# A change to a kernel

A Trainium2 kernel in raw Bass. Each change is traced through the code before it is run; then its result is given, and at the end why.

## The inputs

From the reference program:

~~~python
kernel_name = 'mk_lm_tower_d1_tok_ids512_r4_4382d6'
~~~

The reference program's inputs, by name, type and shape:

~~~text
x: int32 [2, 1024]
L0_tok_emb_weight: float32 [125, 128]
L0_tok_conv_weight: float32 [128, 1, 2]
L0_attn_w_qkv: float32 [1536, 128]
L0_attn_u_qkv: float32 [128]
L0_attn_sigma_qkv: float32 []
L0_attn_w_out: float32 [128, 512]
L0_attn_b_out: float32 [128]
L0_attn_u_out: float32 [512]
L0_attn_sigma_out: float32 []
L0_attn_temperature: float32 []
L0_ffn_controller: float32 [128, 16, 4]
L0_ffn_f1: float32 [128, 16, 4, 32]
L0_ffn_f2: float32 [16, 4, 32, 128]
~~~

## The kernel

This version passes the check below. Parts that the changes do not touch are left out, as marked.

~~~python
import numpy as np
from contextlib import ExitStack
import concourse.bass as bass
from concourse import mybir
F32 = mybir.dt.float32
F32R = mybir.dt.float32r
BF16 = mybir.dt.bfloat16
I32 = mybir.dt.int32
# ... lines 9 to 15 stand in the diff
H, DH = 8, 64
NT = SEQ // P
TILES = B * NT
# ... lines 19 to 22 left out
CW = 2 * P
HALF = SEQ // 2
GROUP = 16
ES = 64
F = 32
PAIRS = B * SEQ // (2 * GROUP)
GROUPS = 2 * PAIRS
PPT = PAIRS // TILES
NK = ES * F // P
QMAX = 127.0
ROUND = 12582912.0
NEG = -3.0e38
# ... lines 35 to 41 stand in the diff
            return ctx.enter_context(nc.sbuf_tensor(name, shape, dt))
        def sem(name):
# ... lines 44 to 49 stand in the diff
        ones = sb("ones", [P, P])
# ... lines 51 to 54 left out
        emb_sb = sb("emb_sb", [P, D])
        conv_sb = sb("conv_sb", [P, 2, D])
        quant = sb("quant", [P, 3 * D])
        table = sb("table", [P, 2, D])
        qs = sb("qs", [P, 8])
        wv_sb = sb("wv_sb", [P, H * DH])
        wo_sb = sb("wo_sb", [P, H // 2, D])
# ... lines 62 to 67 stand in the diff
        x2 = sb("x2", [P, TILES, D])
        x2t = sb("x2t", [P, B * SEQ])
        xt = sb("xt", [P, SEQ])
# ... lines 71 to 73 left out
        q_st = sb("q_st", [P, 2, SEQ], F32R)
        k_hi = sb("k_hi", [P, 2, SEQ], F32R)
        k_lo = sb("k_lo", [P, 2, SEQ], F32R)
        v_all = sb("v_all", [P, NT, H, P], F32R)
        v_slot = sb("v_slot", [P, 2, NT, P], F32R)
# ... lines 79 to 84 left out
        arena = sb("arena", [P, 8 * SEQ])
# ... lines 86 to 90 left out
        one_hot = [probs_flat[:, 2 * SEQ * b:2 * SEQ * b + SEQ + 1] for b in range(B)]
        x2_flat = x2[:, :, :].rearrange("p t d -> p (t d)")
        tok_sb = [x2_flat[:, SEQ * b:SEQ * (b + 1)].bitcast(I32) for b in range(B)]
# ... lines 94 to 104 stand in the diff
        o_pair = arena[:, 6 * SEQ:8 * SEQ].rearrange("p (s n) -> p s n", s=2)
        inter_p = arena[:, :].rearrange("p (j d) -> p j d", d=D)
        v_flat = v_all[:, :, :, :].rearrange("p t h c -> p (t h c)").bitcast(F32)
# ... lines 108 to 114 left out
        logits = arena[:, 0:SEQ]
        wait_passed = sem("wait_passed")
# ... lines 117 to 124 stand in the diff
        setup_pe = sem("setup_pe")
        setup_act = sem("setup_act")
        setup_pool = sem("setup_pool")
        one_hot_ready = sem("one_hot_ready")
        h_mm = sem("h_mm")
        h_ready = sem("h_ready")
# ... lines 131 to 137 left out
        xt_done = sem("xt_done")
# ... lines 139 to 144 stand in the diff
        work_mm = sem("work_mm")
        work_hi = sem("work_hi")
        work_read = sem("work_read")
# ... lines 148 to 183 left out
        N_CONST = 14
        def wait_apart(engine, semaphore, value):
            engine.wait_ge(semaphore, value)
            engine.sem_inc(wait_passed, 1)
# ... lines 188 to 194 stand in the diff
        LAST = {**SUM, (1, 3): "t0", (1, 5): "t1", (1, 7): "l0"}
        PAIR_WORK = [FIRST, MID, MID, SWITCH, AGAIN, MID, MID, LAST, {}]
# ... lines 197 to 207 stand in the diff
        def transposes_bank(t, a, drain):
            return 2 * (t - 1) + a if drain and t > 0 else TRANS + a
        def int_bank(c, q):
            return 4 * ((c + 1) % 2) + q
        def int_parts(c, q):
            experts = inter_t.rearrange("p j (u e) -> p e j u", u=2)
            return (experts[:, 16 * c + q:16 * c + 16:4, :, :],
# ... lines 215 to 221 stand in the diff
                self.index = p + i
                self.step0 = 2 * SPH * p + 2 * SPH * i
                self.chunk0 = 2 * CPH * p + 2 * CPH * i
                self.head_pair = p + i % 4
# ... lines 226 to 232 stand in the diff
                return self.use(*next(x for x in self.work if self.work[x] == kind))
            def high(self, k, t):
# ... lines 235 to 245 left out
        def _(pool):
# ... lines 247 to 267 left out
            pool.wait_ge(const_ready, count[0])
            const(pool.affine_select(out=quad[:, :], in_=quad[:, :], compare_op=ALU.is_ge, fill=0.0,
# ... lines 270 to 282 stand in the diff
                pool.tensor_tensor(rstd[:, tiles], rstd[:, tiles], powers[:, 0:tiles.stop - tiles.start], ALU.pow
# ... lines 284 to 286 left out
            pool.wait_ge(setup_dve, SETUP_RATIO)
            pool.tensor_tensor(norm_sb[:, 26:28], norm_sb[:, 24:26], powers[:, 2 * NT:2 * NT + 2],
                               ALU.pow).then_inc(setup_pool, 1)
            def add_bias(b):
# ... lines 291 to 298 stand in the diff
                pool.wait_ge(x2_done, 4 * j + 4)
                pool.tensor_copy(quarter(x2_hi, j), x2[:, 4 * j:4 * j + 4, :]).then_inc(x2_hi_done, 1)
# ... lines 301 to 317 left out
            def divide(pair):
                for k in range(2):
                    for t in range(SPH):
# ... lines 321 to 328 left out
                        if k == 1 and t < 2 and pair.i > 0:
# ... lines 330 to 332 left out
                            half = slice(t * HALF, (t + 1) * HALF)
                            pool.tensor_tensor(o_pair[:, 0, half], o_pair[:, 0, half], o_pair[:, 1, half],
                                               ALU.add).then_inc(o_summed, 1)
                        if (k, t) == (1, 4) and pair.i == 7:
                            pool.wait_ge(scores_ready, B * SPB - SPH)
# ... lines 338 to 343 stand in the diff
            pool.wait_ge(work_mm, Pair(7).use_of("l0"))
# ... lines 345 to 354 left out
        def _(sp):
            sp.dma_start(emb_sb[0:VOCAB, :], emb).then_inc(tables_loaded, 16)
# ... lines 357 to 363 stand in the diff
                             ).then_inc(w_loaded, 16)
            def head_part(k, which):
                rows = slice(DH * k, DH * (k + 1))
                for part in range(2):
                    half = slice(DH * part, DH * (part + 1))
                    for dst, w, low in ((q_st, 0, part), (k_hi, 1, 0), (k_lo, 1, 1)):
                        if w == which:
                            sp.dma_start(dst[half, k, :].bitcast(F32), pair_qk[rows, w, low, :]
                                         ).then_inc(qk_loaded[k], 16)
            def head_qk(k):
                head_part(k, 0)
                head_part(k, 1)
# ... lines 376 to 398 stand in the diff
                    sp.dma_start(o_pair[side, part, :], o_slot[DH * part:DH * (part + 1), k, :]
                                 ).then_inc(o_moved[k], 16)
# ... lines 401 to 415 stand in the diff
                    wait_apart(sp, work_mm, pair.use_of("k1"))
                    weights(pair.head_pair + 2)
                    wait_apart(sp, qk_split, 4 * pair.index + 4)
                    wait_apart(sp, scores_ready, pair.step0 + SPH)
# ... lines 420 to 433 left out
        def _(pe):
            def embed(c):
                b, bank = c // 2, c if c < 2 else WORK
                for t in range(4 * (c % 2), 4 * (c % 2) + 4):
                    dst = ps[:, bank, (t % 4) * P:(t % 4 + 1) * P]
                    pe.matmul(dst, one_hot[b][:, t * P:(t + 1) * P], table[:, 0, :], start=True, stop=False)
# ... lines 440 to 460 stand in the diff
                if t % 4 == 3:
# ... lines 462 to 492 stand in the diff
                own = t // 4
                for c in (1 - own, own):
                    bank = ps[:, SCORES + 2 * (t % 2) + c, :]
                    q = q_st[:, k, t * P:(t + 1) * P]
                    half = slice(c * HALF, (c + 1) * HALF)
# ... lines 498 to 502 left out
            def transposes(n, t, a, bank, begins):
# ... lines 504 to 508 left out
                for q in range(4):
                    col = (4 * a + q) * P
# ... lines 511 to 522 stand in the diff
                        ins = pe.matmul(ps[:, PV_BANK, 0:CW], v_slot[:, slot, jt, :], src[:, c_local % 2, jt, :],
                                        start=jt == 0 and src is pt_hi, stop=jt == NT - 1 and src is pt_lo)
                if quarter == 3:
                    ins.then_inc(pv_done, 1)
            def lagging(pair, k, t, drain=False):
                n = pair.step0 + k * SPH + t
                fresh = pair.i == 0 and k == 0
                tr = not (fresh and t < T_LAG) and not (drain and t >= T_LAG)
                late = t - PV_LAG - (t % 2 == 0)
                pv = not (fresh and late < 0) and not (drain and late >= 0)
# ... lines 533 to 550 stand in the diff
                    ins = pe.matmul(ps[u * ES:(u + 1) * ES, bank, :], ctrl_sb[:, :],
                                    x2_pairs[:, b * PAIRS // 2:(b + 1) * PAIRS // 2, u, :], start=True, stop=True)
                return ins
            def project_output(src, weights, c, bank):
                for j in range(4):
                    tile = 4 * c + j
                    ins = pe.matmul(ps[:, bank, j * P:(j + 1) * P], src[:, tile * P:(tile + 1) * P], weights,
                                    start=True, stop=True)
                return ins
            def work(pair, k, t):
# ... lines 561 to 578 stand in the diff
                    if kind[0] == "x":
                        pe.wait_ge(xhat_done, 2 * NT)
# ... lines 581 to 677 left out
            for i in range(TILES):
# ... lines 679 to 683 left out
                for j in range(PPT):
                    ins = pe.matmul(ps[32 * j:32 * (j + 1), i % 4, 0:D], perm[:, PPT * i + j, :],
                                    inter_p[:, PPT * i + j, :], start=True, stop=True, tile_position=(0, 32 * j))
# ... lines 687 to 718 stand in the diff
                if which == 0:
                    return act.activation(dst, ps[:, WORK, :], ACT.Copy, scale=q_scale)
                return act.activation(dst, ps[:, WORK, :], ACT.Copy)
# ... lines 722 to 744 stand in the diff
                    high_values(int(kind[1]), WORK).then_inc(work_hi, 1)
                elif kind[0] == "e":
                    tiles = slice(4 * int(kind[1]), 4 * int(kind[1]) + 4)
                    act.activation(h_sb[:, tiles, :], ps[:, WORK, :].rearrange("p (t d) -> p t d", d=D),
                                   ACT.Relu).then_inc(h_ready, 1)
# ... lines 750 to 781 left out
            def exponentials(pair, k, t):
                n = pair.step0 + k * SPH + t
                act.wait_ge(max_done, n + 1)
                if not (pair.i == 0 and k == 0 and t < 4):
                    act.wait_ge(pt_ready, 2 * n - 6)
                act.activation(probs[:, t % 4, :].rearrange("p (a c) -> p a c", a=2),
                               ps[:, SCORES + 2 * (t % 2):SCORES + 2 * (t % 2) + 2, :], ACT.Exp,
                               bias=neg_max[:, t % 4:t % 4 + 1],
                               accum_out=row_sum[:, t % 4:t % 4 + 1]).then_inc(exp_done, 1)
            def pair_steps(pair):
# ... lines 792 to 800 stand in the diff
                    act.wait_ge(taken_mm, i + 1)
                    act.activation(taken[:, :, 8 * i:8 * i + 8].rearrange("p e g -> p g e"),
                                   ps[:, TAKEN + i % 4, :].rearrange("p (g e) -> p g e", e=ES),
                                   ACT.Copy).then_inc(taken_done, 1)
# ... lines 805 to 811 stand in the diff
                               ).then_inc(x2t_done, 1)
# ... lines 813 to 828 left out
        def _(dve):
            count = [0]
            def link(ins):
                count[0] += 1
                ins.then_inc(setup_dve, 1)
                dve.wait_ge(setup_dve, count[0])
            link(dve.memset(qs[:, :], 0.0))
# ... lines 836 to 857 stand in the diff
                dve.memset(one_hot[b][:, 0:1], 0.0).then_inc(one_hot_ready, 1)
# ... lines 859 to 870 stand in the diff
                first, end = NORMS[g]
                for t in range(first, end):
                    dve.wait_ge(stat_done, TILES_BEFORE[g] + t - first + 1)
                    ins = dve.bn_aggr(mv[:, t, :], stats[:, t, :])
                ins.then_inc(setup_norm, 1)
                dve.wait_ge(setup_norm, g + 1)
                dve.tensor_scalar(rstd[:, first:end], mv[:, first:end, 1], EPS, None, ALU.add).then_inc(aggr_done, 1)
            def normalise_tile(t, dst, done):
                dve.tensor_scalar(dst, h_sb[:, t, :], mv[:, t, 0:1], rstd[:, t:t + 1],
                                  ALU.subtract, ALU.mult).then_inc(done, 1)
            for g in range(2):
                dve.wait_ge(h_ready, g + 1)
# ... lines 883 to 930 stand in the diff
            def break_ties(b, bank):
                return dve.tensor_tensor(of_batch(logit, b), ps[:, bank, :].rearrange("p (j t) -> p j t", t=GROUP),
                                         tie[:, :].unsqueeze(1).broadcast_to([P, PAIRS // 2, GROUP]), ALU.add)
            def largest(b):
                dve.tensor_reduce(of_batch(group_max, b), of_batch(logit, b), AXX, ALU.max).then_inc(choose, 1)
# ... lines 936 to 973 left out
            def work(pair, k, t):
# ... lines 975 to 977 left out
                if kind[0] == "s":
                    dve.wait_ge(work_mm, pair.use(k, t))
# ... lines 980 to 990 stand in the diff
                fresh = pair.i == 0 and k == 0
                if (fresh and t < T_LAG) or (drain and t >= T_LAG):
# ... lines 993 to 1005 left out
            def maxima(pair, k, t):
                n = pair.step0 + k * SPH + t
                dve.wait_ge(scores_ready, n + 1)
                dve.tensor_reduce(neg_max[:, t % 4:t % 4 + 1],
                                  ps[:, SCORES + 2 * (t % 2):SCORES + 2 * (t % 2) + 2, :].rearrange(
                                      "p a c -> p (a c)"), AXX, ALU.max, negate=True).then_inc(max_done, 1)
            def pair_steps(pair):
                for k in range(2):
                    for t in range(SPH):
                        maxima(pair, k, t)
# ... lines 1016 to 1021 stand in the diff
                        if pair.i == 0:
# ... lines 1023 to 1066 left out
                    dve.tensor_copy(*int_parts(c, q)).then_inc(int_right, 1)
# ... lines 1068 to 1076 stand in the diff
    import concourse.bacc as bacc
    from concourse.bass_utils import run_bass_kernel_spmd
    a = {k: np.asarray(v) for k, v in inputs.items()}
# ... lines 1080 to 1098 stand in the diff
        "b_out": a["L0_attn_b_out"].reshape(1, D),
        "controller": a["L0_ffn_controller"].reshape(D, ES),
# ... lines 1101 to 1113 left out
~~~

## The check

Each version is built for the chip and then run in the instruction-level simulator with its race detector on. The run must end, and the outputs must be finite and agree with the reference within bounds. A version can fail by a data race, a semaphore race, a deadlock, NaN or inf, wrong values, a read of memory that it has not written, or a refusal by the build. The simulator fills memory that was never written with NaN and refuses most reads of bytes that still belong to an earlier tile.

## Change 1, to the kernel above

~~~diff
--- before.py
+++ after.py
@@ -9,7 +9,6 @@
 ALU = mybir.AluOpType
 ACT = mybir.ActivationFunctionType
 AXX = mybir.AxisListType.X
-MAX_OVER_PARTITIONS = bass.bass_isa.ReduceOp.max
 P = 128
 B, SEQ, D = 2, 1024, 128
 VOCAB = 125
@@ -35,7 +34,7 @@
 EPS = 1e-5
 TIE = 1e-6 / (GROUP - 1)
 T_LAG, PV_LAG = 3, 5
-def layer_kernel(nc, tok, emb, conv, w_pairs, wv, wqkv_rows, u_qkv, wo_pairs, wo_twice, wo_rows, u_out,
+def layer_kernel(nc, tok, emb, conv, w_pairs, w_twice, wv, wqkv_rows, u_cols, wo_pairs, wo_twice, wo_rows,
                  sigma_qkv, sigma_out, temperature, b_out, controller, f1, f2, out):
     with ExitStack() as ctx:
         def sb(name, shape, dt=F32):
@@ -44,6 +43,7 @@
             return ctx.enter_context(nc.semaphore(name))
         ps = ctx.enter_context(nc.psum_tensor("ps", [P, 8, 512], F32))
         SCORES, TRANS, PV_BANK, WORK = 0, 4, 6, 7
+        top, v_ps, u2_ps, square_ps = ps[:, 2, 0:VOCAB], ps[:, 3, 0:13], ps[:, WORK, 0:5], ps[:, 3, 0:4]
         ident = sb("ident", [P, P])
         ident_b = sb("ident_b", [P, P], BF16)
         neg_diag = sb("neg_diag", [P, P], BF16)
@@ -62,6 +62,7 @@
         wo_last = sb("wo_last", [P, 2, D])
         sig = sb("sig", [P, 3])
         norm_sb = sb("norm_sb", [P, 32])
+        u_sb = sb("u_sb", [P, 1 + H // 2])
         w_slot = sb("w_slot", [P, 2, P])
         b_sb = sb("b_sb", [P, D])
         h_sb = sb("h_sb", [P, TILES, D])
@@ -94,11 +95,10 @@
         hidden = probs_flat[:, 0:2 * SEQ].rearrange("p (k g) -> p k g", g=GROUPS)
         result = probs_flat[:, 2 * SEQ:4 * SEQ].rearrange("p (t d) -> p t d", d=D)
         perm = x2t[:, :].rearrange("p (j t) -> p j t", t=2 * GROUP)
-        wu_sb = arena[:, 0:12 * P].rearrange("p (t d) -> p t d", d=D)
+        wt_sb = arena[:, 0:8 * P].rearrange("p (i w c) -> p i w c", w=2, c=P)
         wr_sb = arena[:, 12 * P:24 * P].rearrange("p (t d) -> p t d", d=D)
         wor_sb = arena[:, 24 * P:24 * P + H * DH]
-        wou_sb = arena[:, 28 * P:28 * P + H * DH]
-        uo_row, u_row = xt[:, 0:H * DH], xt[:, H * DH:H * DH + D]
+        twice_sb = arena[:, 28 * P:32 * P].rearrange("p (w k c) -> p w k c", w=2, k=2)
         x_hat = [arena[:, 4 * SEQ:5 * SEQ].rearrange("p (t d) -> p t d", d=D), x2[:, NT:TILES, :]]
         pair_qk = arena[:, 0:4 * SEQ].rearrange("p (w l n) -> p w l n", w=2, l=2)
         o_slot = arena[:, 4 * SEQ:6 * SEQ].rearrange("p (s n) -> p s n", s=2)
@@ -117,8 +117,11 @@
         const_ready = sem("const_ready")
         tok_loaded = [sem(f"tok_loaded{b}") for b in range(B)]
         tables_loaded = sem("tables_loaded")
-        wqkv_loaded = sem("wqkv_loaded")
-        wout_loaded = sem("wout_loaded")
+        wt_loaded = sem("wt_loaded")
+        proj_loaded = sem("proj_loaded")
+        twice_loaded = sem("twice_loaded")
+        rows_loaded = sem("rows_loaded")
+        sig_loaded = sem("sig_loaded")
         attn_loaded = sem("attn_loaded")
         ffn_loaded = sem("ffn_loaded")
         setup_dve = sem("setup_dve")
@@ -139,6 +142,9 @@
         v_mm = sem("v_mm")
         v_hi_done = sem("v_hi_done")
         v_lo_done = sem("v_lo_done")
+        first_mm = sem("first_mm")
+        first_hi = sem("first_hi")
+        first_lo = sem("first_lo")
         w_loaded = sem("w_loaded")
         qk_loaded = [sem(f"qk_loaded{i}") for i in range(2)]
         vs_loaded = [sem(f"vs_loaded{i}") for i in range(2)]
@@ -188,7 +194,8 @@
         SUM = {(1, 2): "s0", (1, 4): "s1"}
         QK = {(0, 3): "q0", (0, 5): "q1", (0, 7): "k0", (1, 1): "k1"}
         MID = {**QK, **SUM}
-        FIRST = {(0, 0): "e2", (0, 1): "e3", **QK}
+        FIRST = {(0, 0): "e2", (0, 1): "e3", (0, 4): "dk0", (0, 5): "dk1", (0, 6): "dq0", (0, 7): "dq1",
+                 (1, 1): "q0", (1, 2): "q1", (1, 3): "k0", (1, 4): "k1"}
         SWITCH = {(0, 0): "x0", (0, 1): "x1", (0, 2): "q0", (0, 3): "q1", (0, 5): "k0", (0, 7): "k1",
                   (1, 0): "v0", (1, 1): "v1", (1, 3): "v2", (1, 5): "v3", (1, 6): "v4", (1, 7): "v5", **SUM}
         AGAIN = {(0, 0): "v6", (0, 1): "v7", **MID}
@@ -197,11 +204,11 @@
         def order(work):
             return sorted(work)
         def highs(work):
-            return [x for x in order(work) if work[x][0] == "v"]
+            return [x for x in order(work) if work[x][0] in "dv"]
         def splits(work):
             return [x for x in order(work) if work[x][0] in "qk"]
-        USES = [4 + sum(len(w) for w in PAIR_WORK[:i]) for i in range(9)]
-        HIGHS = [4 + sum(len(highs(w)) for w in PAIR_WORK[:i]) for i in range(9)]
+        USES = [sum(len(w) for w in PAIR_WORK[:i]) for i in range(9)]
+        HIGHS = [sum(len(highs(w)) for w in PAIR_WORK[:i]) for i in range(9)]
         NORMS = [(0, 4), (4, 8), (8, 16), (0, 8), (8, 12), (12, 16)]
         TILES_BEFORE = [sum(b - a for a, b in NORMS[:g]) for g in range(len(NORMS))]
         LAST_OUTPUTS = [(0, 0, WORK), (0, 1, TRANS), (1, 0, TRANS + 1), (1, 1, WORK)]
@@ -215,7 +222,8 @@
                     ps[:, int_bank(c, q), :].rearrange("p (k j u) -> p k j u", k=4, u=2))
         CHOICES = (0, 1, PV_BANK, WORK)
         TAKEN = 2
-        SETUP_QK = {"k0": WORK, "k1": 0, "q0": 1, "q1": 2}
+        FIRST_HEAD = {"dk0": WORK, "dk1": TRANS, "dq0": 2, "dq1": TRANS + 1}
+        FIRST_VALUES = [PV_BANK, TRANS, TRANS + 1, PV_BANK, TRANS, TRANS + 1, PV_BANK, WORK]
         class Pair:
             def __init__(self, i, p=0):
                 self.work, self.b, self.i = PAIR_WORK[i], i // 4, i
@@ -226,7 +234,7 @@
                 self.head = 2 * p + 2 * (i % 4)
                 self.uses = len(MID) * p + USES[i]
                 self.highs = HIGHS[i]
-                self.slot_loads = 16 * p + 16 * (i + 1)
+                self.slot_loads = 16 * p + 16 * i
             def use(self, k, t):
                 return self.uses + order(self.work).index((k, t)) + 1
             def use_of(self, kind):
@@ -270,13 +278,6 @@
                                      base=31, pattern=[[32, 4]], channel_multiplier=-1))
             const(pool.tensor_scalar(tie[:, :], tie[:, :], TIE, 1.0, ALU.mult, ALU.mult))
             assert count[0] == N_CONST
-            pool.wait_ge(setup_dve, 3)
-            pool.partition_all_reduce(qs[:, 1:2], qs[:, 0:1], P, MAX_OVER_PARTITIONS).then_inc(setup_pool, 1)
-            pool.wait_ge(wqkv_loaded, 32)
-            pool.tensor_tensor(wu_sb, wr_sb, u_row.unsqueeze(1).broadcast_to([P, 12, D]), ALU.mult
-                               ).then_inc(setup_pool, 1)
-            pool.wait_ge(wout_loaded, 16 * 5)
-            pool.tensor_tensor(wou_sb, wor_sb, uo_row, ALU.mult).then_inc(setup_pool, 1)
             def deviations(g):
                 tiles = slice(*NORMS[g])
                 pool.wait_ge(aggr_done, g + 1)
@@ -291,8 +292,6 @@
                 pool.wait_ge(xhat_done, NT * (b + 1))
                 pool.tensor_tensor(h_sb[:, b * NT:(b + 1) * NT, :], h_sb[:, b * NT:(b + 1) * NT, :],
                                    b_sb[:, :].unsqueeze(1).broadcast_to([P, NT, D]), ALU.add).then_inc(bias_added, 1)
-            pool.wait_ge(attn_loaded, 64)
-            add_bias(0)
             def quarter(parts, j):
                 return parts[j // 2][:, 4 * (j % 2):4 * (j % 2) + 4, :]
             def token_high(j):
@@ -338,6 +337,9 @@
                             token_high(0)
                         if (k, t) == (1, 5) and pair.i == 7:
                             token_high(1)
+                        if (k, t) == (1, 5) and pair.i == 0:
+                            pool.wait_ge(attn_loaded, 32)
+                            add_bias(0)
                         if (k, t) == (1, 7) and pair.i == 0:
                             add_bias(1)
             run_pairs(pool, divide)
@@ -357,7 +359,7 @@
             sp.dma_start(conv_sb[0:VOCAB, :, :].rearrange("p k d -> p (k d)"),
                          conv.rearrange("(o k) d -> o (k d)", o=1).partition_broadcast(VOCAB)
                          ).then_inc(tables_loaded, 16)
-            for b in range(B):
+            def tokens(b):
                 sp.dma_start(tok_sb[b], tok[b:b + 1, :].partition_broadcast(P)).then_inc(tok_loaded[b], 16)
             def weights(index):
                 sp.dma_start(w_slot[:, :, :].rearrange("p w c -> p (w c)"), w_pairs[index, :, :]
@@ -376,23 +378,20 @@
             def head_v(h, k):
                 sp.dma_start(v_slot[:, k, :, :].bitcast(F32), v_all[:, :, h, :].bitcast(F32)
                              ).then_inc(vs_loaded[k], 16)
-            sp.dma_start(uo_row, u_out.partition_broadcast(P)).then_inc(wout_loaded, 16)
-            sp.dma_start(wor_sb, wo_rows).then_inc(wout_loaded, 16)
-            weights(0)
-            sp.dma_start(wv_sb[:, :], wv).then_inc(attn_loaded, 16)
+            tokens(0)
+            sp.dma_start(u_sb[:, :], u_cols).then_inc(wt_loaded, 16)
+            sp.dma_start(wt_sb.rearrange("p i w c -> p i (w c)"), w_pairs[0:H // 2].rearrange("i d c -> d i c")
+                         ).then_inc(wt_loaded, 16)
+            sp.dma_start(wv_sb[:, :], wv).then_inc(proj_loaded, 16)
+            sp.dma_start(wo_sb[:, :, :], wo_pairs).then_inc(proj_loaded, 16)
+            sp.dma_start(twice_sb.rearrange("p w k c -> p (w k c)"), w_twice).then_inc(twice_loaded, 16)
+            tokens(1)
+            weights(1)
             sp.dma_start(b_sb[:, :], b_out.partition_broadcast(P)).then_inc(attn_loaded, 16)
-            sp.dma_start(wo_sb[:, :, :], wo_pairs).then_inc(attn_loaded, 16)
             sp.dma_start(wo_last[:, :, :], wo_twice).then_inc(attn_loaded, 16)
             sp.dma_start(ctrl_sb[:, :], controller).then_inc(ffn_loaded, 16)
             sp.dma_start(f1_sb[:, :], f1).then_inc(ffn_loaded, 16)
             sp.dma_start(f2_sb[:, :, :], f2).then_inc(ffn_loaded, 16)
-            sp.wait_ge(work_read, 2)
-            head_part(0, 1)
-            sp.wait_ge(work_read, 4)
-            head_part(0, 0)
-            weights(1)
-            sp.wait_ge(v_lo_done, NT)
-            head_v(0, 0)
             def move_output(k):
                 side = slice(DH * k, DH * (k + 1))
                 for part in range(2):
@@ -401,15 +400,14 @@
             def pair_loads(pair):
                 if pair.i > 0:
                     wait_apart(sp, scores_ready, pair.step0)
-                head_qk(1)
+                    head_qk(1)
                 if pair.i == 4:
                     wait_apart(sp, work_read, pair.use_of("v7"))
                     wait_apart(sp, pv_done, pair.chunk0 - CPH)
                     head_v(0, 0)
                 if pair.i > 0:
                     wait_apart(sp, pv_done, pair.chunk0)
-                head_v(pair.head + 1, 1)
-                if pair.i > 0:
+                    head_v(pair.head + 1, 1)
                     wait_apart(sp, o_done, pair.chunk0)
                     move_output(1)
                 if pair.i < 7:
@@ -440,21 +438,31 @@
                     ins = pe.matmul(dst, one_hot[b][:, 1 + t * P:1 + (t + 1) * P], table[:, 1, :],
                                     start=False, stop=True)
                 return ins
+            pe.wait_ge(const_ready, N_CONST)
+            pe.wait_ge(setup_dve, SETUP_DIAG)
+            pe.matmul(top, ones[0:VOCAB, :], quant[0:VOCAB, 0:VOCAB], start=True, stop=True).then_inc(setup_pe, 1)
+            pe.wait_ge(wt_loaded, 32)
+            for t in range(12):
+                if t == 8:
+                    pe.wait_ge(proj_loaded, 32)
+                rows = wt_sb[:, t % 4, t // 4, :] if t < 8 else wv_sb[:, (t - 8) * P:(t - 7) * P]
+                pe.matmul(v_ps[:, t:t + 1], rows, u_sb[:, 0:1], start=True, stop=True)
+            for j in range(H // 2):
+                last = pe.matmul(v_ps[:, 12:13], wo_sb[:, j, :], u_sb[:, 1 + j:2 + j], start=j == 0,
+                                 stop=j == H // 2 - 1)
+            last.then_inc(setup_pe, 1)
             pe.wait_ge(setup_dve, SETUP_TABLES)
             pe.wait_ge(one_hot_ready, 2)
             embed(0).then_inc(h_mm, 1)
             embed(1).then_inc(h_mm, 1)
-            pe.wait_ge(setup_dve, SETUP_VECTORS)
+            pe.wait_ge(rows_loaded, 32)
+            pe.wait_ge(setup_act, 2)
             for t in range(12):
-                last = pe.matmul(ps[:, 6, 0:1], wr_sb[:, t, :], norm_sb[:, t:t + 1],
-                                 start=t == 0, stop=t == 11)
-            last.then_inc(setup_pe, 1)
+                pe.matmul(u2_ps[:, 0:1], wr_sb[:, t, :], norm_sb[:, t:t + 1], start=t == 0, stop=t == 11)
             for t in range(4):
-                last = pe.matmul(ps[:, 7, t:t + 1], wor_sb[:, t * P:(t + 1) * P], norm_sb[:, 12:13],
+                last = pe.matmul(u2_ps[:, 1 + t:2 + t], wor_sb[:, t * P:(t + 1) * P], norm_sb[:, 12:13],
                                  start=True, stop=True)
             last.then_inc(setup_pe, 1)
-            pe.wait_ge(setup_act, 3)
-            pe.wait_ge(const_ready, N_CONST)
             for t in range(NT):
                 pe.wait_ge(xhat_done, t + 1)
                 ins = pe.transpose(ps[:, 5 + t // 4, (t % 4) * P:(t % 4 + 1) * P], x_hat[0][:, t, :], ident[:, :])
@@ -462,31 +470,38 @@
                     ins.then_inc(xt_mm, 1)
             def project_values(t, bank):
                 return pe.matmul(ps[:, bank, :], xt[:, t * P:(t + 1) * P], wv_sb[:, :], start=True, stop=True)
-            def project_qk(kind, bank=WORK):
+            def project_qk(kind):
                 which, c = "qk".index(kind[0]), int(kind[1])
-                return pe.matmul(ps[:, bank, :], w_slot[:, which, :], xt[:, c * HALF:(c + 1) * HALF],
+                return pe.matmul(ps[:, WORK, :], w_slot[:, which, :], xt[:, c * HALF:(c + 1) * HALF],
                                  start=True, stop=True)
-            pe.wait_ge(h_ready, 2)
-            pe.wait_ge(w_loaded, 16)
-            for kind in SETUP_QK:
-                pe.wait_ge(xt_done, int(kind[1]) + 1)
-                project_qk(kind, SETUP_QK[kind]).then_inc(work_mm, 1)
-                if kind == "k0":
+            def project_twice(kind, k, bank):
+                which, c = "qk".index(kind[1]), int(kind[2])
+                return pe.matmul(ps[:, bank, :], twice_sb[:, which, k, :], xt[:, c * HALF:(c + 1) * HALF], start=True, stop=True)
+            pe.wait_ge(twice_loaded, 16)
+            for kind, bank in FIRST_HEAD.items():
+                pe.wait_ge(xt_done, int(kind[2]) + 1)
+                project_twice(kind, 0, bank).then_inc(first_mm, 1)
+                if kind == "dk0":
                     pe.wait_ge(setup_dve, SETUP_SQUARES)
-                    pe.matmul(ps[:, 4, 0:4], ones[:, :], norm_sb[:, 18:22], start=True, stop=True
+                    pe.matmul(square_ps, ones[:, :], norm_sb[:, 18:22], start=True, stop=True
                               ).then_inc(setup_pe, 1)
-            pe.wait_ge(attn_loaded, 64)
-            pe.wait_ge(setup_dve, SETUP_RATIO)
-            for t in range(NT):
-                if t == 3:
-                    pe.wait_ge(work_read, 1)
-                if t >= 4:
-                    pe.wait_ge(v_lo_done, t - 3)
-                project_values(t, 4 + t % 4).then_inc(v_mm, 1)
-            pe.wait_ge(work_read, 4)
+            def first_values(t):
+                for i in (2 * t, 2 * t + 1):
+                    if i == 2:
+                        pe.wait_ge(first_lo, 4)
+                    if i >= 3:
+                        pe.wait_ge(v_lo_done, 2 * min(i - 2, 4))
+                    if i == 7:
+                        pe.wait_ge(work_read, 2)
+                    project_values(i, FIRST_VALUES[i]).then_inc(v_mm, 1)
             def scores(pair, k, t):
                 n = pair.step0 + k * SPH + t
-                if t == 0:
+                if pair.i == 0:
+                    if k == 0 and t == 0:
+                        pe.wait_ge(first_lo, 3)
+                    if k == 1 and t in (0, 4):
+                        pe.wait_ge(work_read, pair.use_of("dq1" if t else "dq0"))
+                elif t == 0:
                     pe.wait_ge(qk_loaded[k], 6 * pair.slot_loads)
                 if not (pair.i == 0 and k == 0 and t < 2):
                     pe.wait_ge(exp_done, n - 1)
@@ -511,12 +526,14 @@
                     ins = pe.transpose(ps[:, bank, q * P:(q + 1) * P],
                                        probs[:, (t - T_LAG) % 4, col:col + P], ident[:, :])
                 ins.then_inc(pt_ready, 1)
-            def values(chunk, c_local, slot, slot_loads, quarter, begins):
+            def values(chunk, c_local, slot, slot_loads, quarter, begins, direct):
                 if quarter == 0:
                     pe.wait_ge(lo_done, 4 * chunk + 4)
                     if not begins:
                         pe.wait_ge(o_done, chunk)
-                    if c_local == 0:
+                    if begins:
+                        pe.wait_ge(v_lo_done, 2 * NT)
+                    if c_local == 0 and not direct:
                         pe.wait_ge(vs_loaded[slot], slot_loads)
                 for jt in (2 * quarter, 2 * quarter + 1):
                     for src in (pt_hi, pt_lo):
@@ -533,18 +550,19 @@
                 c_local = late // 2 % CPH
                 chunk = pair.chunk0 + k * CPH + late // 2
                 slot = k if late >= 0 else 1 - k
-                loads = pair.slot_loads - (16 if k == 0 and late < 0 else 0)
                 if fresh and t == T_LAG:
-                    pe.wait_ge(v_lo_done, NT)
+                    pe.wait_ge(v_lo_done, 12)
                 for half in range(2):
                     if tr:
                         transposes(n, t, half, transposes_bank(t, half, drain),
                                    (fresh and t == T_LAG) or (drain and t > 0))
+                if fresh and t < 4:
+                    first_values(t)
                 work(pair, k, t)
                 for half in range(2):
                     if pv:
-                        values(chunk, c_local, slot, loads, half + (2 if t % 2 == 0 else 0),
-                               fresh and t == PV_LAG)
+                        values(chunk, c_local, slot, pair.slot_loads, half + (2 if t % 2 == 0 else 0),
+                               fresh and t == PV_LAG, pair.i == 0 and (k, late) >= (0, 0))
             def expert_logits(b, bank):
                 x2_pairs = x2t[:, :].rearrange("p (j u t) -> p j u t", u=2, t=GROUP)
                 for u in range(2):
@@ -561,18 +579,21 @@
                 kind = pair.work.get((k, t))
                 if not kind:
                     return
-                pe.wait_ge(work_read, pair.use(k, t) - 1)
+                if kind != "e2":
+                    pe.wait_ge(work_read, pair.use(k, t) - 1)
                 if kind == "q0":
-                    pe.wait_ge(w_loaded, 16 * (pair.index + 2))
+                    pe.wait_ge(w_loaded, 16 * (pair.index + 1))
                 if kind in ("q0", "q1") and pair.i == 3:
                     pe.wait_ge(xt_done, 2 + int(kind[1]) + 1)
                 if kind[0] in "qk":
                     ins = project_qk(kind)
+                elif kind[0] == "d":
+                    pe.wait_ge(v_lo_done, 2 * NT)
+                    ins = project_twice(kind, 1, WORK)
                 elif kind[0] == "v":
                     ins = project_values(int(kind[1]), WORK)
                 elif kind[0] == "e":
                     pe.wait_ge(one_hot_ready, 2 * B)
-                    pe.wait_ge(v_lo_done, NT)
                     ins = embed(int(kind[1]))
                 elif kind[0] in "xt":
                     c = int(kind[1])
@@ -687,32 +708,32 @@
                 ins.then_inc(res_mm, 1)
         @block.scalar
         def _(act):
-            act.dma_start(u_row, u_qkv.partition_broadcast(P)).then_inc(wqkv_loaded, 16)
-            act.dma_start(wr_sb, wqkv_rows).then_inc(wqkv_loaded, 16)
             for i, x in enumerate((sigma_qkv, sigma_out, temperature)):
-                act.dma_start(sig[:, i:i + 1], x.partition_broadcast(P)).then_inc(wout_loaded, 16)
+                act.dma_start(sig[:, i:i + 1], x.partition_broadcast(P)).then_inc(sig_loaded, 16)
+            act.wait_ge(tok_loaded[0], 16)
+            act.dma_start(wr_sb, wqkv_rows).then_inc(rows_loaded, 16)
+            act.dma_start(wor_sb, wo_rows).then_inc(rows_loaded, 16)
             def embedded(c):
                 act.wait_ge(h_mm, c + 1)
                 act.activation(h_sb[:, 4 * c:4 * c + 4, :], ps[:, c, :].rearrange("p (t d) -> p t d", d=D),
                                ACT.Relu).then_inc(h_ready, 1)
-            act.wait_ge(wout_loaded, 16 * 5)
+            act.wait_ge(sig_loaded, 48)
             act.activation(norm_sb[:, 28:29], sig[:, 2:3], ACT.Exp).then_inc(setup_act, 1)
+            act.wait_ge(setup_pe, 2)
+            act.activation(norm_sb[:, 0:13], v_ps, ACT.Copy).then_inc(setup_act, 1)
             embedded(0)
             embedded(1)
-            act.wait_ge(setup_pe, 1)
-            act.activation(norm_sb[:, 13:14], ps[:, 6, 0:1], ACT.Copy).then_inc(setup_act, 1)
-            act.wait_ge(setup_pe, 2)
-            act.activation(norm_sb[:, 14:18], ps[:, 7, 0:4], ACT.Copy).then_inc(setup_act, 1)
+            act.wait_ge(setup_pe, 3)
+            act.activation(norm_sb[:, 13:18], u2_ps, ACT.Copy).then_inc(setup_act, 1)
             for c in range(2):
                 act.wait_ge(xt_mm, c + 1)
                 act.activation(xt[:, c * HALF:(c + 1) * HALF], ps[:, 5 + c, :], ACT.Copy).then_inc(xt_done, 1)
             q_scale, v_scale = norm_sb[:, 31:32], norm_sb[:, 29:30]
-            def high_qk(kind, bank):
-                which, c = "qk".index(kind[0]), int(kind[1])
-                dst = pair_qk[:, which, 0, c * HALF:(c + 1) * HALF].bitcast(F32R)
-                if which == 0:
-                    return act.activation(dst, ps[:, bank, :], ACT.Copy, scale=q_scale)
-                return act.activation(dst, ps[:, bank, :], ACT.Copy)
+            def high_twice(kind, k, bank):
+                half = slice(int(kind[2]) * HALF, (int(kind[2]) + 1) * HALF)
+                if kind[1] == "q":
+                    return act.activation(q_st[:, k, half], ps[:, bank, :], ACT.Copy, scale=q_scale)
+                return act.activation(k_hi[:, k, half], ps[:, bank, :], ACT.Copy)
             def whole_qk(kind):
                 which, c = "qk".index(kind[0]), int(kind[1])
                 dst = pair_qk[:, which, 1, c * HALF:(c + 1) * HALF]
@@ -722,23 +743,30 @@
             def high_values(t, bank):
                 return act.activation(v_all[:, t, :, 0:DH], ps[:, bank, :].rearrange("p (h c) -> p h c", c=DH),
                                       ACT.Copy, scale=v_scale)
-            for j, kind in enumerate(SETUP_QK):
-                act.wait_ge(work_mm, j + 1)
-                if kind == "q0":
+            for j, (kind, bank) in enumerate(FIRST_HEAD.items()):
+                act.wait_ge(first_mm, j + 1)
+                if kind == "dq0":
                     act.wait_ge(setup_dve, SETUP_SCALES)
-                high_qk(kind, SETUP_QK[kind]).then_inc(work_hi, 1)
-            for t in range(NT):
-                act.wait_ge(v_mm, t + 1)
-                high_values(t, 4 + t % 4).then_inc(v_hi_done, 1)
+                high_twice(kind, 0, bank).then_inc(first_hi, 1)
+            def first_values(t):
+                for i in (2 * t, 2 * t + 1):
+                    act.wait_ge(v_mm, i + 1)
+                    bank = ps[:, FIRST_VALUES[i], :].rearrange("p (h c) -> p h c", c=DH)
+                    act.activation(v_slot[:, 0:2, i, 0:DH], bank[:, 0:2, :], ACT.Copy, scale=v_scale
+                                   ).then_inc(v_hi_done, 1)
+                    act.activation(v_all[:, i, 2:H, 0:DH], bank[:, 2:H, :], ACT.Copy, scale=v_scale
+                                   ).then_inc(v_hi_done, 1)
             def work(pair, k, t):
                 kind = pair.work.get((k, t))
                 if not kind or kind[0] in "sl":
                     return
                 act.wait_ge(work_mm, pair.use(k, t))
                 if kind[0] in "qk":
-                    if kind == "q0":
+                    if kind == "q0" and pair.i > 0:
                         act.wait_ge(qk_loaded[1], 6 * pair.slot_loads)
                     whole_qk(kind).then_inc(work_read, 1)
+                elif kind[0] == "d":
+                    high_twice(kind, 1, WORK).then_inc(work_hi, 1)
                 elif kind[0] == "v":
                     if kind == "v0":
                         act.wait_ge(vs_loaded[1], pair.slot_loads)
@@ -792,9 +820,14 @@
                 for k in range(2):
                     for t in range(SPH):
                         lagging(pair, k, t)
+                        first = pair.i == 0 and k == 0 and t < 4
+                        if first:
+                            first_values(t)
+                            exponentials(pair, k, t)
                         work(pair, k, t)
                         output(pair, k, t)
-                        exponentials(pair, k, t)
+                        if not first:
+                            exponentials(pair, k, t)
             run_pairs(act, pair_steps)
             def take(tiles):
                 for i in tiles:
@@ -805,7 +838,7 @@
             for t in range(PV_LAG):
                 lagging(Pair(8), 0, t, drain=True)
                 output(Pair(8), 0, t, drain=True)
-            act.wait_ge(vs_loaded[1], 16 * 8)
+            act.wait_ge(vs_loaded[1], 16 * 7)
             for c in range(2):
                 act.wait_ge(x2t_mm, c + 1)
                 act.activation(x2t[:, (2 + c) * HALF:(3 + c) * HALF], ps[:, TRANS + c, :], ACT.Copy
@@ -836,22 +869,21 @@
             link(dve.memset(table[:, :, :], 0.0))
             dve.wait_ge(tables_loaded, 32)
             link(dve.tensor_reduce(qs[0:VOCAB, 0:1], emb_sb[0:VOCAB, :], AXX, ALU.max, apply_absolute_value=True))
-            link(dve.tensor_reduce(qs[0:VOCAB, 2:3], conv_sb[0:VOCAB, :, :].rearrange("p k d -> p (k d)"), AXX,
-                                   ALU.max, apply_absolute_value=True))
-            dve.wait_ge(setup_pool, 1)
-            link(dve.tensor_scalar(qs[0:VOCAB, 3:5], qs[0:VOCAB, 1:3], 1.0 / QMAX, None, ALU.mult))
-            link(dve.reciprocal(qs[0:VOCAB, 5:7], qs[0:VOCAB, 3:5]))
-            parts = [(emb_sb[0:VOCAB, :], quant[0:VOCAB, 0:D], 0),
-                     (conv_sb[0:VOCAB, :, :].rearrange("p k d -> p (k d)"), quant[0:VOCAB, D:3 * D], 1)]
-            for w, q, i in parts:
+            dve.wait_ge(const_ready, N_CONST)
+            link(dve.tensor_scalar(quant[0:VOCAB, 0:VOCAB], ident[0:VOCAB, 0:VOCAB], qs[0:VOCAB, 0:1], None, ALU.mult))
+            assert count[0] == SETUP_DIAG
+            def scale(i):
+                link(dve.tensor_scalar(qs[0:VOCAB, 3 + i:4 + i], qs[0:VOCAB, 1 + i:2 + i], 1.0 / QMAX, None, ALU.mult))
+                link(dve.reciprocal(qs[0:VOCAB, 5 + i:6 + i], qs[0:VOCAB, 3 + i:4 + i]))
+            def quantise(w, q, i):
                 link(dve.tensor_scalar(q, w, qs[0:VOCAB, 5 + i:6 + i], ROUND, ALU.mult, ALU.add))
                 link(dve.tensor_scalar(q, q, ROUND, qs[0:VOCAB, 3 + i:4 + i], ALU.subtract, ALU.mult))
                 link(dve.tensor_tensor(q, q, w, ALU.subtract))
                 link(dve.tensor_tensor(q, w, q, ALU.add))
-            for k in range(2):
-                link(dve.tensor_tensor(table[0:VOCAB, k, :], quant[0:VOCAB, 0:D],
-                                       quant[0:VOCAB, D * (k + 1):D * (k + 2)], ALU.mult))
-            assert count[0] == SETUP_TABLES
+            conv_flat = conv_sb[0:VOCAB, :, :].rearrange("p k d -> p (k d)")
+            link(dve.tensor_reduce(qs[0:VOCAB, 2:3], conv_flat, AXX, ALU.max, apply_absolute_value=True))
+            scale(1)
+            quantise(conv_flat, quant[0:VOCAB, D:3 * D], 1)
             def rows_of(b):
                 dve.wait_ge(tok_loaded[b], 16)
                 dve.wait_ge(const_ready, N_CONST)
@@ -859,12 +891,14 @@
                 dve.tensor_scalar(one_hot[b][:, 1:SEQ + 1], tok_sb[b], float(VOCAB - 1), vocab_id[:, :],
                                   ALU.min, ALU.is_equal).then_inc(one_hot_ready, 1)
             rows_of(0)
-            dve.wait_ge(setup_pool, 2)
-            link(dve.tensor_reduce(norm_sb[:, 0:12], wu_sb, AXX, ALU.add))
-            dve.wait_ge(setup_pool, 3)
-            link(dve.tensor_reduce(norm_sb[:, 12:13], wou_sb, AXX, ALU.add))
-            assert count[0] == SETUP_VECTORS
-            rows_of(1)
+            dve.wait_ge(setup_pe, 1)
+            link(dve.tensor_reduce(qs[0:VOCAB, 1:2], top[0:VOCAB, :], AXX, ALU.max))
+            scale(0)
+            quantise(emb_sb[0:VOCAB, :], quant[0:VOCAB, 0:D], 0)
+            for k in range(2):
+                link(dve.tensor_tensor(table[0:VOCAB, k, :], quant[0:VOCAB, 0:D],
+                                       quant[0:VOCAB, D * (k + 1):D * (k + 2)], ALU.mult))
+            assert count[0] == SETUP_TABLES
             def tile_statistics(t):
                 dve.bn_stats(stats[:, t, :], h_sb[:, t, :]).then_inc(stat_done, 1)
             def variances(g):
@@ -883,48 +917,60 @@
                 for t in range(*NORMS[g]):
                     tile_statistics(t)
                 variances(g)
+            sq = norm_sb[:, 22:24]
+            scratch = quant[:, 0:12]
+            def squares(a, n, col):
+                v = norm_sb[:, a:a + n]
+                link(dve.tensor_tensor(scratch[:, 0:n], v, v, ALU.mult))
+                link(dve.tensor_reduce(norm_sb[:, col:col + 1], scratch[:, 0:n], AXX, ALU.add))
+            dve.wait_ge(setup_act, 2)
+            squares(0, 12, 18)
+            squares(12, 1, 19)
             for g in range(2):
                 dve.wait_ge(rstd_done, g + 1)
                 for t in range(*NORMS[g]):
                     normalise_tile(t, x_hat[0][:, t, :], xhat_done)
             dve.wait_ge(setup_act, 3)
-            sq = norm_sb[:, 22:24]
-            scratch = quant[:, 0:12]
-            for a, n, col in ((0, 12, 18), (12, 1, 19), (13, 1, 20), (14, 4, 21)):
-                v = norm_sb[:, a:a + n]
-                link(dve.tensor_tensor(scratch[:, 0:n], v, v, ALU.mult))
-                link(dve.tensor_reduce(norm_sb[:, col:col + 1], scratch[:, 0:n], AXX, ALU.add))
+            squares(13, 1, 20)
+            squares(14, 4, 21)
             assert count[0] == SETUP_SQUARES
-            dve.wait_ge(setup_pe, 3)
-            link(dve.reciprocal(sq, ps[:, 4, 2:4]))
-            link(dve.tensor_tensor(norm_sb[:, 24:26], ps[:, 4, 0:2], sq, ALU.mult))
+            dve.wait_ge(setup_pe, 4)
+            link(dve.reciprocal(sq, square_ps[:, 2:4]))
+            link(dve.tensor_tensor(norm_sb[:, 24:26], square_ps[:, 0:2], sq, ALU.mult))
             assert count[0] == SETUP_RATIO
-            dve.wait_ge(setup_pool, 4)
-            dve.wait_ge(wout_loaded, 16 * 5)
-            dve.wait_ge(setup_act, 3)
+            dve.wait_ge(setup_pool, 1)
+            dve.wait_ge(sig_loaded, 48)
             link(dve.tensor_tensor(norm_sb[:, 29:31], norm_sb[:, 26:28], sig[:, 0:2], ALU.mult))
             link(dve.scalar_tensor_tensor(norm_sb[:, 31:32], norm_sb[:, 29:30], norm_sb[:, 28:29],
                                           norm_sb[:, 29:30], ALU.mult, ALU.mult))
             assert count[0] == SETUP_SCALES
             q_scale, v_scale, o_scale = norm_sb[:, 31:32], norm_sb[:, 29:30], norm_sb[:, 30:31]
             dve.wait_ge(const_ready, N_CONST)
-            def low_qk(kind, bank):
-                which, c = "qk".index(kind[0]), int(kind[1])
-                high = pair_qk[:, which, 0, c * HALF:(c + 1) * HALF]
-                dst = pair_qk[:, which, 1, c * HALF:(c + 1) * HALF].bitcast(F32R)
-                if which == 0:
-                    return dve.scalar_tensor_tensor(dst, ps[:, bank, :], q_scale, high, ALU.mult, ALU.subtract)
-                return dve.tensor_tensor(dst, ps[:, bank, :], high, ALU.subtract)
+            def low_twice(kind, k, bank):
+                half = slice(int(kind[2]) * HALF, (int(kind[2]) + 1) * HALF)
+                if kind[1] == "q":
+                    low = q_st[DH:P, k, half]
+                    return dve.scalar_tensor_tensor(low, ps[DH:P, bank, :], q_scale[DH:P, :], low.bitcast(F32),
+                                                    ALU.mult, ALU.subtract)
+                return dve.tensor_tensor(k_lo[:, k, half], ps[:, bank, :], k_hi[:, k, half].bitcast(F32), ALU.subtract)
             def low_values(t, bank):
                 return dve.scalar_tensor_tensor(
                     v_all[:, t, :, DH:P], ps[:, bank, :].rearrange("p (h c) -> p h c", c=DH), v_scale,
                     v_all[:, t, :, 0:DH].bitcast(F32), ALU.mult, ALU.subtract)
-            for j, kind in enumerate(SETUP_QK):
-                dve.wait_ge(work_hi, j + 1)
-                low_qk(kind, SETUP_QK[kind]).then_inc(work_read, 1)
-            for t in range(NT):
-                dve.wait_ge(v_hi_done, t + 1)
-                low_values(t, 4 + t % 4).then_inc(v_lo_done, 1)
+            for j, (kind, bank) in enumerate(FIRST_HEAD.items()):
+                dve.wait_ge(first_hi, j + 1)
+                low_twice(kind, 0, bank).then_inc(first_lo, 1)
+            rows_of(1)
+            def first_values(t):
+                for i in (2 * t, 2 * t + 1):
+                    bank = ps[:, FIRST_VALUES[i], :].rearrange("p (h c) -> p h c", c=DH)
+                    dve.wait_ge(v_hi_done, 2 * i + 2)
+                    dve.scalar_tensor_tensor(v_slot[:, 0:2, i, DH:P], bank[:, 0:2, :], v_scale,
+                                             v_slot[:, 0:2, i, 0:DH].bitcast(F32), ALU.mult, ALU.subtract
+                                             ).then_inc(v_lo_done, 1)
+                    dve.scalar_tensor_tensor(v_all[:, i, 2:H, DH:P], bank[:, 2:H, :], v_scale,
+                                             v_all[:, i, 2:H, 0:DH].bitcast(F32), ALU.mult, ALU.subtract
+                                             ).then_inc(v_lo_done, 1)
             def of_batch(a, b):
                 return a[:, b * PAIRS // 2:(b + 1) * PAIRS // 2]
             logit = logits.rearrange("p (j t) -> p j t", t=GROUP)
@@ -980,11 +1026,14 @@
                     add_output((pair.i - 1) // 4 * NT + 4 * int(kind[1]), WORK)
                     return
                 if kind == "l0":
-                    dve.wait_ge(qk_loaded[1], 6 * 16 * 8)
+                    dve.wait_ge(qk_loaded[1], 6 * 16 * 7)
                     dve.wait_ge(work_mm, pair.use(k, t))
                     break_ties(0, WORK).then_inc(work_read, 1)
                     return
                 dve.wait_ge(work_hi, pair.high(k, t))
+                if kind[0] == "d":
+                    low_twice(kind, 1, WORK).then_inc(work_read, 1)
+                    return
                 low_values(int(kind[1]), WORK).then_inc(work_read, 1)
             def lagging(pair, k, t, drain=False):
                 n = pair.step0 + k * SPH + t
@@ -1016,6 +1065,8 @@
                         if not (pair.i == 0 and k == 0 and t == 0):
                             reciprocals(pair, k, t)
                         lagging(pair, k, t)
+                        if pair.i == 0 and k == 0 and t < 4:
+                            first_values(t)
                         work(pair, k, t)
                         if (k, t) == (1, 7) and pair.i in (0, 4):
                             dve.wait_ge(bias_added, 1 + pair.i // 4)
@@ -1068,9 +1119,9 @@
             for i in range(TILES):
                 dve.wait_ge(res_mm, i + 1)
                 dve.tensor_tensor(result[:, i, :], ps[:, i % 4, 0:D], h_sb[:, i, :], ALU.add).then_inc(result_done, 1)
-SETUP_TABLES = 16
-SETUP_VECTORS = SETUP_TABLES + 2
-SETUP_SQUARES = SETUP_VECTORS + 8
+SETUP_DIAG = 4
+SETUP_TABLES = 20
+SETUP_SQUARES = SETUP_TABLES + 8
 SETUP_RATIO = SETUP_SQUARES + 2
 SETUP_SCALES = SETUP_RATIO + 2
 def kernel(**inputs):
@@ -1080,19 +1131,20 @@
     w = a["L0_attn_w_qkv"]
     wo = a["L0_attn_w_out"]
     pairs = w[:2 * H * DH].reshape(2, H // 2, P, D).transpose(1, 3, 0, 2).reshape(H // 2, D, 2 * P)
+    first = w[:2 * H * DH].reshape(2, H, DH, D)[:, :2]
     wo_t = wo.reshape(D, H, DH).transpose(2, 1, 0)
     arrays = {
         "tok": a["x"].astype(np.int32, copy=False),
         "emb": a["L0_tok_emb_weight"],
         "conv": a["L0_tok_conv_weight"].reshape(D, 2).T,
         "w_pairs": np.concatenate([pairs, pairs[:2]], axis=0),
+        "w_twice": np.stack([first, first], axis=2).transpose(4, 0, 1, 2, 3).reshape(D, 4 * P),
         "wv": w[2 * H * DH:].T,
         "wqkv_rows": w.reshape(12, P, D).transpose(1, 0, 2),
-        "u_qkv": a["L0_attn_u_qkv"].reshape(1, D),
+        "u_cols": np.concatenate([a["L0_attn_u_qkv"].reshape(1, D), a["L0_attn_u_out"].reshape(H // 2, P)]).T,
         "wo_pairs": wo_t.reshape(DH, H // 2, 2, D).transpose(2, 0, 1, 3).reshape(P, H // 2, D),
         "wo_twice": np.concatenate([wo_t[:, H - 2:], wo_t[:, H - 2:]], axis=0),
         "wo_rows": wo,
-        "u_out": a["L0_attn_u_out"].reshape(1, H * DH),
         "sigma_qkv": a["L0_attn_sigma_qkv"].reshape(1, 1),
         "sigma_out": a["L0_attn_sigma_out"].reshape(1, 1),
         "temperature": a["L0_attn_temperature"].reshape(1, 1),
~~~

### Trace

1. Hunks in order.
   - The reduce constant goes, and the signature gains `w_twice` and `u_cols`.
   - New PSUM views: `top` (bank 2), `v_ps` and `square_ps` (bank 3), `u2_ps` (bank 7). New `u_sb`; arena views `wt_sb` and `twice_sb`.
   - Semaphores split into `wt_loaded`, `proj_loaded`, `twice_loaded`, `rows_loaded`, `sig_loaded`; `first_mm/hi/lo` added.
   - `FIRST`, `highs`, `USES`, `HIGHS`, `slot_loads` and the bank tables change.
   - Pool loses three setup ops, and `add_bias(0)` moves. SP loads are reordered and the first-head loads dropped.
   - PE gets matmul-based setup, `project_twice` and `first_values`, with new waits in `scores`, `values` and `lagging`.
   - ACT and DVE get the matching halves. `SETUP_*` and the host arrays change.

2. Does the link count agree with the constants? `qs` memset 1, `table` memset 2, emb reduce 3, diagonal 4 = SETUP_DIAG. The conv reduce makes 5, `scale(1)` 7, `quantise` 11, `top` reduce 12, `scale(0)` 14, `quantise` 18, two tables 20 = SETUP_TABLES. Four `squares` add 8, then 2 and 2. All agree.

3. Is `top` a valid cross-partition maximum? `ones[0:VOCAB,:]` against a 125x125 diagonal leaves each partition holding the 125 row maxima; the reduce gives the global one. The emb quantise overwrites `quant[:,0:128]` only after `dve.wait_ge(setup_pe, 1)`; conv meanwhile writes columns 128 to 383. The read and write are ordered.

4. Setup handshakes. `setup_pe` counts top 1, v 2, u2 3, square 4. ACT takes v at 2 (`setup_act` 2) and u2 at 3. PE waits `setup_act` 2 before reading `norm_sb[:,0:13]`. ACT embeds banks 0 and 1 between these, needing only `h_mm`, which PE issues before its `setup_act` wait. DVE waits `setup_act` 2, then 3, then `setup_pe` 4. Pool now contributes one `setup_pool` increment and DVE waits for 1. No cycle appears.

5. Do the values match the old product? `wt_sb[:, t%4, t//4, :]` transposed gives row block t of W for q and k, in the order of `wqkv_rows`; t=8..11 use `wv_sb`. The accumulation in column 12 starts after columns 0 to 11 are finished, so its clearing of bank bits, which the Trainium skill's PSUM page describes as bits and not data, harms none. In `u2_ps` column 0 likewise completes before columns 1 to 4. `u_cols` is [128,5], matching `u_sb`.

6. Arena overlap: `wt_sb` 0..1023, `wr_sb` 1536..3071, `wor_sb` 3072..3583, `twice_sb` 3584..4095, `x_hat[0]` from 4096. The first overwrite is `whole_qk` of q0 at (1,1). It waits for a `work_mm` value later than all four k=1 d projections, the last readers of `twice_sb`.

7. First-head banks. dk0 goes to bank 7 after `xt_done` 1, which ACT issues after reading u2. dk1 uses 4; dq0 uses 2, whose `top` was read before the tables; dq1 uses 5 after `xt_done` 2, so the transposes there are read. Square uses 3 after `setup_act` 2 emptied `v_ps`. ACT waits SETUP_SCALES at dq0; DVE computes scales before entering its `first_lo` loop; PE has issued square after dk0. No circular wait.

8. Duplicated layout: output partitions are (copy, dh). ACT writes `q_st` high on all rows, then DVE replaces rows 64..127 with the low part, same-position in place; `k_hi` and `k_lo` hold both copies. That is what `head_part` moved: high/low for q, repeated k. Each DVE op has one PSUM tensor, legal.

9. `first_values` banks 6,4,5,6,4,5,6,7. i=0: bank 6 is free since dq1 waited `xt_done` 2. i=1: bank 4, covered by `first_lo` 3 in scores. i=2: bank 5, `first_lo` 4. i=3: `v_lo_done` 2, both reads of i=0. i=4: 4. i=5: 6. i=6: 8, both reads of i=3. i=7: bank 7, `work_read` 2 after e3. The t=3 transposes need banks 4 and 5, and 12 covers i=0..5. PV begins with 16, covering i=6; dk0 at (0,4) waits 16, covering i=7. DVE waits `2*i+2`, so ACT has finished both reads of that bank.

10. Can this stall? At t=0 ACT runs `first_values(0)` (PE issued `v_mm` in `lagging(0)`), then exp, then e2. DVE runs maxima, then `first_values(0)`. At t=2 PE needs `exp_done` 1, supplied. At t=3 PE issues transposes before `first_values(3)`, and ACT `lagging(3)` precedes its own `first_values(3)`: the same order. The PE loop placing `scores` is left out; one step ahead still leaves dq0 at (0,6) before scores of (1,0).

11. Is `one_hot[1]` overwritten early? It occupies probs slots 2 and 3's first column. ACT now runs exp(1) before e3's work, but still waits for e3's `work_mm` before exp(2). `rows_of(1)` moved after the first-head lows; e2 still waits `one_hot_ready` 4. e2 itself drops its `work_read` wait, but bank 7's earlier dk0 was read by `first_lo` 1.

12. Counters. FIRST has 10 entries, so USES[1]=10, as 4+6 before. Highs are 4 d entries, so HIGHS[3]=4. Weights: one load before pair 0, `16*(index+1)`. `qk_loaded` for pair 1 wants 96, one `head_qk`. At the end seven loads per side match 16*7. Pair 3's v0 waits 48, three loads.

13. Does `values` with unmodified `slot_loads` break for the previous head? For late=-6,-4,-2, `c_local` is 1,2,3, so the `vs_loaded` wait never fires there. `direct` covers pair 0's heads, both written into `v_slot` by ACT and DVE.

14. Dropped `attn_loaded 64`: `wv_sb` and `wo_sb` are covered by `proj_loaded` 32 on PE; `b_sb` and `wo_last` by Pool's 32 before `add_bias(0)`, passed to DVE by `bias_added`. The late reader of `wo_last` is left out, but it is many handshakes later. v_all heads 0 and 1 stay unwritten until SWITCH, and their first move is after v7.

15. No fault stands. The riskiest access is the reuse of banks 4 to 7 by `first_values`, closed by `v_lo_done`, `2 * min(i - 2, 4)`, and the later waits for 12 and 16. Some unseen PE ordering remains. The forecast is a pass.

Verdict before the run: it passes the check (chance of passing: 77 in 100).

### Result

The version passed the check. It also gave the right result on a Trainium2 chip.

## Why change 1 passed

A near version failed with a data race:

~~~text
PsumBankConflict: PSUM bank conflict (core 0): Activation READ(ps) and the earlier PE WRITE(ps) both use PSUM bank 7, partitions 0-31, and nothing orders them: the earlier instruction is PE instruction #128 and engine Activation is only synchronized with PE instructions through #114.
Prior Instruction I-1194 :  PE Matmult wait:S[work_read]>=2 out=[dt.float32@ps_set+3584:[[4096, 128], [1, 512]]] in=[dt.float32@xt_set:[[1024, 128], [1, 512]], dt.float32@arena_set+3968:[[8192, 128], [1, 128]]] start_tensor_calc=True stop_tensor_calc=True tile_size=(128, 128) tile_position=(0, 0)  update:S[work_mm]++1
[cut]
~~~

From that version to this one:

~~~diff
--- before.py
+++ after.py
@@ -589,4 +589,5 @@
                     ins = project_qk(kind)
                 elif kind[0] == "d":
+                    pe.wait_ge(v_lo_done, 2 * NT)
                     ins = project_twice(kind, 1, WORK)
                 elif kind[0] == "v":
~~~

The tightest reuse is bank 7 (`WORK`) in pair 0. `FIRST_VALUES` puts value tile 7 there at t=3, after `work_read` 2 shows that "e3" has been read. One step later "dk0" at (0, 4) writes the same bank. Its general wait is `pe.wait_ge(work_read, pair.use(k, t) - 1)`, and `use` is 3, so it again asks only for 2; tile 7's readers never raise `work_read`.

The line that holds is `pe.wait_ge(v_lo_done, 2 * NT)`. Each tile adds two `v_lo_done` increments on DVE, issued after `dve.wait_ge(v_hi_done, 2 * i + 2)`, so 16 means both ACT reads and both DVE reads of tile 7 are over.

The near version lacks exactly that line. The writer it prints is "dk0": bank offset 3584, weights at 3968 (3584 + 3 × 128, w=1 and k=1), `S[work_read]>=2`, `S[work_mm]++1`. The message does not name the ACT read; it is likely one of tile 7's two `first_values` activations, since ACT knows PE only through #114.

The message states the rule, two engines unordered on one bank, and the Trainium skill's PSUM page does too: such accesses must be ordered by bank and quadrant, because the hardware does not arbitrate.

The trace in hindsight. The forecast was right. Step 9 decided it: "dk0 at (0,4) waits 16, covering i=7" is the very line whose absence fails.

One detail is false. Step 6 says "The first overwrite is `whole_qk` of q0"; q0 writes arena elements 1024 to 1535, which lie between `wt_sb` (ending at 1023) and `wr_sb` (from 1536). Among the printed `whole_qk` writes, q1 is the first to hit a listed buffer, and k1 at (1, 4) the first to hit `twice_sb`. Its ordering conclusion stands.

Step 10 rested on the left-out PE loop, step 13 on the left-out `CPH`, and step 14 on left-out handshakes for `wo_last`. The pass settles these for the simulator; the chip run gave right values.

To carry over. When a change puts a new producer into a shared PSUM bank, check that the next writer of that bank is ordered after that producer's own last reader, for example by a wait on a semaphore that this reader raises, and not only after the bank's usual users.
